# A change to a kernel

A Trainium2 kernel in Tile for eight cores. Each change is traced through the code before it is run; then its result is given, and at the end why.

## The inputs

From the reference program:

~~~python
kernel_name = 'mk_seq_postln_d1_jaxref_r4_a18bfd'
~~~

The reference program's inputs, by name, type and shape, before any split over the cores:

~~~text
L0_attn_x: bfloat16 [4, 1024, 256]
L0_attn_Wq_down: bfloat16 [256, 1024]
L0_attn_Wk_down: bfloat16 [256, 1024]
L0_attn_Wv_down: bfloat16 [256, 1024]
L0_attn_Wq_up_c: bfloat16 [64, 8]
L0_attn_Wq_up_e: bfloat16 [64, 8]
L0_attn_Wk_up_c: bfloat16 [64, 8]
L0_attn_Wk_up_e: bfloat16 [64, 8]
L0_attn_Wv_up: bfloat16 [64, 16]
L0_attn_Wc: bfloat16 [256, 256]
L0_ffn_router_w: bfloat16 [8, 256]
L0_ffn_router_b: bfloat16 [8]
L0_ffn_temperature: bfloat16 [1]
L0_ffn_wg: bfloat16 [8, 256, 512]
L0_ffn_wp: bfloat16 [8, 256, 512]
L0_ffn_wo: bfloat16 [8, 512, 256]
~~~

## The kernel

This version passes the check below. Parts that the changes do not touch are left out, as marked.

~~~python
import math
import ml_dtypes
import numpy as np
import concourse.bass as bass
from concourse import mybir
F32 = mybir.dt.float32
BF16 = mybir.dt.bfloat16
F32R = mybir.dt.float32r
I32 = mybir.dt.int32
AF = mybir.ActivationFunctionType
ALU = mybir.AluOpType
AX = mybir.AxisListType
D_LO = 4.0e-31
D_HI = 1.0e36
def input_shard_spec():
    return {}
def _tables():
    inv = 1.0 / 10000.0 ** (np.arange(0, 8, 2, dtype=np.float32) / np.float32(8.0))
    inv8 = np.concatenate([inv, inv]).astype(np.float32)
    t = np.arange(1024, dtype=np.float32)
    ang = t[:, None] * inv8[None, :]
    sgn = np.where(np.arange(8) % 2 == 0, -1.0, 1.0).astype(np.float32)
    cs = np.concatenate([np.cos(ang), np.sin(ang) * sgn], 1).astype(np.float32)
    ident = np.eye(128, dtype=np.float32)
# ... lines 25 to 28 left out
    par = []
# ... lines 30 to 33 left out
    par = np.stack(par, 0)
    fb = np.concatenate([np.tile(t[None, :], (128, 1)), np.arange(128)[:, None]], 1)
    return ident.astype(ml_dtypes.bfloat16), par.astype(np.float32), fb.astype(np.float32)
def _plain(tc, nc, ins, out_d, fb_d, env):
    wk, ident, identf, kcs, ones = env["wk"], env["ident"], env["identf"], env["kcs"], env["ones"]
# ... lines 39 to 42 left out
    ):
        def ps2(dtype=F32):
            return fbp.tile([128, 1024 if dtype == F32 else 2048], dtype, name="fbps", tag="fbps")
        tab = fb.tile([128, 1025], F32, name="tab")
        nc.sync.dma_start(out=tab[:], in_=fb_d[:, :])
        ST = fb.tile([128, 48], BF16, name="fST")
        pieces = [("k_up_c", 16, 8), ("k_up_e", 24, 8), ("v_up", 32, 16), ("q_up_c", 0, 8), ("q_up_e", 8, 8)]
        for n, c0, w in pieces:
            nc.sync.dma_start(out=ST[:, c0:c0 + w], in_=ins["L0_attn_W" + n][:, :].unsqueeze(0).to_broadcast([2, 64, w]))
        WU = fb.tile([128, 3, 32], F32, name="fWU")
# ... lines 53 to 57 left out
        WCf = fb.tile([128, 2, 256], F32, name="fWC")
        nc.vector.tensor_copy(WCf[:], env["WC"][:])
        RWT = fb.tile([128, 2, 8], F32, name="fRWT")
# ... lines 61 to 64 left out
        X = fb.tile([128, 8, 256], BF16, name="fX")
        XT = fb.tile([128, 2, 1024], BF16, name="fXT")
        V8 = fb.tile([128, 8, 16, 16], F32, name="fV8")
        T4 = [h_[:].bitcast(F32).rearrange("p (g n) -> p g n", g=4) for h_ in env["H"]]
        X1 = fb.tile([128, 8, 256], F32, name="fX1")
        X1T = fb.tile([128, 2, 1024], BF16, name="fX1T")
        S8 = fb.tile([128, 8, 8], F32, name="fS8")
        GM = fb.tile([128, 8, 8], F32, name="fGM")
        MB = fb.tile([128, 1024], F32, name="fMB")
        row = fb.tile([128, 1], F32, name="frow")
        with tc.For_i(0, 4, 1) as b:
# ... lines 76 to 81 left out
            QK = fb.tile([128, 2, 8, 16, 16], F32, name="fQK", tag="fA")
            QKV = [QK[:, 0], QK[:, 1], V8[:]]
            for t, nm in enumerate("qkv"):
                wd = fb.tile([128, 2, 1024], BF16, name="fWD", tag="fWD")
                nc.sync.dma_start(out=wd[:], in_=ins["L0_attn_W%s_down" % nm].rearrange("(k p) n -> p k n", p=128))
                for m in range(8):
# ... lines 88 to 92 left out
                    lat = fb.tile([128, 1024], F32, name="flat", tag="big", bufs=2)
# ... lines 94 to 99 left out
            for t in range(2):
                for n in range(8):
                    pad = fb.tile([128, 16, 32], F32, name="fpad", tag="fpad", bufs=2)
# ... lines 103 to 106 left out
                    t2 = fb.tile([128, 16, 8], F32, name="ft2", tag="ft2", bufs=2)
# ... lines 108 to 119 left out
            with tc.For_i(0, 8, 1) as i:
                QI = fb.tile([128, 4, 128], F32, name="fQI", tag="fQI")
# ... lines 122 to 124 left out
                Y = fb.tile([128, 256], F32, name="fY", tag="fY")
                for h in range(16):
# ... lines 127 to 131 left out
                    sb = fb.tile([128, 1024], F32, name="fsb", tag="big", bufs=2)
                    nc.vector.scalar_tensor_tensor(sb[:], pS[:], 0.25, MB[:], ALU.mult, ALU.add)
                    mx = fb.tile([128, 4], F32, name="fmx", tag="fmx", bufs=2)
# ... lines 135 to 142 left out
                    PT = fb.tile([128, 1024], F32, name="fPT", tag="fPT")
# ... lines 144 to 149 left out
                def transposed(src, name, dtype=F32):
                    pt = ps2()
                    for k in range(2):
                        nc.tensor.transpose(pt[:, k * 128:(k + 1) * 128], src[:, k * 128:(k + 1) * 128], identf)
                    o = fb.tile([128, 2, 128], F32, name=name, tag=name)
                    nc.vector.tensor_copy(o[:], pt[:, 0:256].rearrange("p (k n) -> p k n", k=2))
                    return o
                YT = transposed(Y, "fYT")
# ... lines 158 to 160 left out
                pre = fb.tile([128, 256], F32, name="fpre", tag="fpre")
                nc.vector.tensor_copy(pre[:], X[:, bass.ds(i, 1), :].rearrange("p o c -> p (o c)"))
                nc.vector.tensor_tensor(pre[:], pw[:, 0:256], pre[:], ALU.add)
                x1 = fb.tile([128, 256], F32, name="fx1", tag="fx1")
# ... lines 165 to 171 left out
                sr = fb.tile([128, 8], F32, name="fsr", tag="fsr")
# ... lines 173 to 175 left out
            def sm(name, shape):
                return fb.tile([128] + shape, F32, name=name, tag=name)
# ... lines 178 to 195 left out
            for it in range(3):
                if it:
                    nc.vector.tensor_tensor(T[:], K[:], bt(V[:]), ALU.mult)
                    nc.vector.tensor_reduce(R[:], T[:], AX.X, ALU.add)
                    nc.vector.reciprocal(R[:], R[:])
                nc.vector.tensor_tensor(U[:], K[:], be(R[:]), ALU.mult)
                pc = ps2()
                nc.tensor.matmul(pc[:, 0:64], lhsT=ones[:], rhs=U[:].rearrange("p t e -> p (t e)"), start=True, stop=True)
                nc.vector.tensor_reduce(V[:], pc[:, 0:64].rearrange("p (t e) -> p e t", t=8), AX.X, ALU.add)
                nc.vector.reciprocal(V[:], V[:])
            nc.vector.tensor_tensor(U[:], U[:], bt(V[:]), ALU.mult)
            top, gs, ts = sm("ftop", [8, 8]), sm("fgs", [8]), sm("fts", [8])
            nc.vector.tensor_reduce(gs[:], U[:], AX.X, ALU.add)
            nc.vector.tensor_scalar_add(gs[:], gs[:], 1e-8)
            nc.vector.reciprocal(gs[:], gs[:])
            nc.vector.tensor_tensor(U[:], U[:], be(gs[:]), ALU.mult)
            for t in range(8):
                nc.vector.max(top[:, t, :], U[:, t, :])
            nc.vector.tensor_tensor(ts[:].unsqueeze(2), top[:, :, 0:1], top[:, :, 1:2], ALU.add)
            nc.vector.tensor_scalar_add(ts[:], ts[:], 1e-8)
            nc.vector.reciprocal(ts[:], ts[:])
            nc.vector.tensor_tensor(GM[:], U[:], top[:, :, 1:2].to_broadcast([128, 8, 8]), ALU.is_ge)
            nc.vector.tensor_tensor(GM[:], GM[:], U[:], ALU.mult)
            nc.vector.tensor_tensor(GM[:], GM[:], be(ts[:]), ALU.mult)
            WO = fb.tile([128, 4, 8, 256], BF16, name="fWO", tag="fA")
            for e in range(8):
                nc.sync.dma_start(out=WO[:, :, e, :], in_=ins["L0_ffn_wo"][e].rearrange("(k p) n -> p k n", p=128))
            with tc.For_i(0, 8, 1) as i:
                xi = fb.tile([128, 2, 128], BF16, name="fxi", tag="fxi")
                nc.vector.tensor_copy(xi[:], X1T[:, :, bass.ds(i * 128, 128)])
                gi = fb.tile([128, 8], F32, name="fgi", tag="fgi")
                nc.vector.tensor_copy(gi[:], GM[:, bass.ds(i, 1), :].rearrange("p o e -> p (o e)"))
                acc = fb.tile([128, 256], F32, name="facc", tag="facc")
                nc.vector.tensor_scalar_mul(acc[:], X1[:, bass.ds(i, 1), :].rearrange("p o c -> p (o c)"), 2.0)
                for e in range(8):
                    pg = ps2()
                    for w, W in enumerate((env["WG"], env["WP"])):
                        for f in range(4):
                            for k in range(2):
                                nc.tensor.matmul(pg[:, w * 512 + f * 128:w * 512 + (f + 1) * 128], lhsT=W[:, k, e, f * 128:(f + 1) * 128],
                                                 rhs=xi[:, k, :], start=k == 0, stop=k == 1)
                    gr = fb.tile([128, 512], BF16, name="fgr", tag="fgr", bufs=2)
                    nc.scalar.activation(gr[:], pg[:, 0:512], AF.Relu)
                    hh = fb.tile([128, 512], BF16, name="fhh", tag="fhh", bufs=2)
                    nc.vector.tensor_tensor(hh[:], pg[:, 512:1024], gr[:], ALU.mult)
                    po = ps2()
                    for f in range(4):
                        nc.tensor.matmul(po[:, 0:256], lhsT=hh[:, f * 128:(f + 1) * 128], rhs=WO[:, f, e, :], start=f == 0, stop=f == 3)
                    nc.vector.scalar_tensor_tensor(acc[:], po[:, 0:256], gi[:, e:e + 1], acc[:], ALU.mult, ALU.add)
                ob = fb.tile([128, 256], BF16, name="fob", tag="fob")
                layernorm([ob[:]], [acc[:]])
                nc.sync.dma_start(out=out_d[bass.ds(b, 1), bass.ds(i * 128, 128), :].rearrange("o n c -> (o n) c"), in_=ob[:])
def kernel(tc, ins, outs):
    nc = tc.nc
# ... lines 250 to 253 left out
    par_d = nc.inline_tensor(par_np, name="par_tab")
    x_d = ins["L0_attn_x"]
    out_d = outs[0]
    pid = nc.partition_id()
    batch = pid // 2
    par = pid % 2
    with (
        tc.sbuf_pool(name="cst", bufs=1) as cst,
        tc.sbuf_pool(name="work", bufs=2) as wk,
    ):
        nc.scalar.preload_act_table_set("natural_log_exp_and_others")
        stc = tc.sbuf_pool(name="stp", bufs=1)
        stp = stc.__enter__()
        pp = [None]
        def mm(dtype=F32):
            n = 512 if dtype == F32 else 1024
            return pp[0].tile([128, n], dtype, name="mm", tag="mm")
        mm_ctx = tc.psum_pool(name="mmp", bufs=3)
        pp[0] = mm_ctx.__enter__()
        sc_ctx = tc.psum_pool(name="sc", bufs=2)
        scp = sc_ctx.__enter__()
        acc_ctx = tc.psum_pool(name="acc", bufs=1)
        accp = acc_ctx.__enter__()
        def big(dtype=F32):
            return scp.tile([128, 1024 if dtype == F32 else 2048], dtype, name="sc", tag="sc")
        warm = cst.tile([128, 512], BF16, name="warm")
        nc.vector.memset(warm[:], 0.0)
        wps = accp.tile([128, 512], F32, name="acc", tag="acc")
        for _ in range(9):
            nc.tensor.matmul(wps[:], lhsT=warm[:, 0:128], rhs=warm[:], start=True, stop=True)
        H = [cst.tile([128, 8192], BF16, name="H%d" % t) for t in range(2)]
        X = H[0][:, 6144:8192].rearrange("p (n c) -> p n c", n=8)
        WD = {n: H[0][:, 2048 * m:2048 * (m + 1)].rearrange("p (k n) -> p k n", k=2) for m, n in enumerate("kvq")}
        KP = H[1][:].rearrange("p (g n) -> p g n", g=8)
        xb = x_d[bass.ds(batch, 1), :, :].rearrange("o (n p) c -> p (o n) c", p=128)
        identt = cst.tile([128, 128], BF16, name="identt")
        wd_src = {n: ins["L0_attn_W%s_down" % n].rearrange("(k p) n -> p k n", p=128) for n in "kvq"}
        nc.scalar.dma_start(out=identt[:], in_=ident_d[:, :])
        nc.sync.dma_start(out=WD["k"], in_=wd_src["k"])
        ident = identt[:]
        ST = stp.tile([128, 48], BF16, name="ST")
        pieces = [("k_up_c", 16, 8), ("k_up_e", 24, 8), ("v_up", 32, 16), ("q_up_c", 0, 8), ("q_up_e", 8, 8)]
        for n, c0, w in pieces:
            nc.scalar.dma_start(out=ST[:, c0:c0 + w], in_=ins["L0_attn_W" + n][:, :].unsqueeze(0).to_broadcast([2, 64, w]))
        nc.sync.dma_start(out=WD["v"], in_=wd_src["v"])
        nc.sync.dma_start(out=X[:, 0:4, :], in_=xb[:, 0:4, :])
        nc.sync.dma_start(out=WD["q"], in_=wd_src["q"])
        XQ = cst.tile([128, 4, 256], BF16, name="XQ")
        xq_src = x_d[bass.ds(batch, 1), :, :].rearrange("o (i j two) c -> two j (o i) c", i=4, two=2)
        nc.scalar.dma_start(out=XQ[:], in_=xq_src[bass.ds(par, 1), :, :, :].rearrange("o j i c -> (o j) i c"))
        part = cst.tile([128, 708], F32, name="part")
        nc.sync.dma_start(out=part[:], in_=par_d[bass.ds(par, 1), :, :].rearrange("o p n -> (o p) n"))
        maskt = part[:, 0:384]
        qcs = part[:, 384:448].rearrange("p (i c) -> p i c", i=4)
        kcs = part[:, 448:576].rearrange("p (i c) -> p i c", i=8)
        identf = part[:, 576:704]
        nc.sync.dma_start(out=X[:, 4:8, :], in_=xb[:, 4:8, :])
        WC = cst.tile([128, 2, 256], BF16, name="WC")
        nc.gpsimd.dma_start(out=WC[:], in_=ins["L0_attn_Wc"].rearrange("(k p) n -> p k n", p=128))
        RW = cst.tile([8, 256], BF16, name="RW")
        nc.gpsimd.dma_start(out=RW[:], in_=ins["L0_ffn_router_w"][:, :])
        RB = cst.tile([128, 16], BF16, name="RB")
        nc.gpsimd.dma_start(out=RB[:, 0:8], in_=ins["L0_ffn_router_b"][:].unsqueeze(0).to_broadcast([128, 8]))
        nc.gpsimd.dma_start(out=RB[:, 8:9], in_=ins["L0_ffn_temperature"][:].unsqueeze(0).to_broadcast([128, 1]))
        WG = cst.tile([128, 2, 8, 512], BF16, name="WG")
        WP = cst.tile([128, 2, 8, 512], BF16, name="WP")
        for e in range(8):
            nc.sync.dma_start(out=WG[:, :, e, :], in_=ins["L0_ffn_wg"][e].rearrange("(k p) n -> p k n", p=128))
            nc.sync.dma_start(out=WP[:, :, e, :], in_=ins["L0_ffn_wp"][e].rearrange("(k p) n -> p k n", p=128))
        WU = stp.tile([128, 3, 32], BF16, name="WU")
        nc.vector.memset(WU[:], 0.0)
        for n, c0 in ((0, 16), (1, 32), (2, 0)):
            for hh in range(2):
                sl = slice(64 * hh, 64 * hh + 64)
                nc.vector.tensor_copy(WU[sl, n, 16 * hh:16 * hh + 16], ST[sl, c0:c0 + 16])
        NT = 4
        TR = [stp.tile([128, 16, 64], BF16, name="TR%d" % r) for r in range(NT + 4)]
# ... lines 331 to 333 left out
        for i in range(4):
            nc.vector.memset(TR[NT + i][:, :, 49:64], 0.0)
            nc.vector.tensor_copy(TR[NT + i][:, :, 48:49], part[:, 704 + i:705 + i].unsqueeze(1).to_broadcast([128, 16, 1]))
        VA = stp.tile([128, 8, 16, 64], F32R, name="VA")
        for kb in range(8):
# ... lines 339 to 342 left out
        NP = 4
        Pring = [stp.tile([128, 2, 512], F32R, name="P%d" % r) for r in range(NP)]
        ones = cst.tile([128, 128], F32, name="ones")
        nc.gpsimd.memset(ones[:], 1.0)
        epsb = cst.tile([128, 1], F32, name="epsb")
        nc.gpsimd.memset(epsb[:], 1e-5)
        XT = stp.tile([128, 2, 1024], BF16, name="XT")
        XQT = stp.tile([128, 2, 512], BF16, name="XQT")
        WKV = stp.tile([128, 2, 2, 512], BF16, name="WKV")
        WQ = stp.tile([128, 2, 2, 256], BF16, name="WQ")
        QP = stp.tile([128, 8, 512], BF16, name="QP")
        KL = [(k, l) for k in range(2) for l in range(2)]
        def xt4(dst, src):
            ps = mm(BF16)
            for k in range(2):
                for n in range(4):
                    nc.tensor.transpose(ps[:, (k * 4 + n) * 128:(k * 4 + n + 1) * 128], src[:, n, k * 128:(k + 1) * 128], ident)
            nc.vector.tensor_copy(dst, ps[:].rearrange("p (k n) -> p k n", k=2))
        def fold_t(n):
            wdt = stp.tile([128, 8, 256], BF16, name="WDT" + n, tag="WDT", bufs=2)
            ps = big(BF16)
            for m in range(8):
                for k in range(2):
                    nc.tensor.transpose(ps[:, (m * 2 + k) * 128:(m * 2 + k + 1) * 128],
                                        WD[n][:, k, m * 128:(m + 1) * 128], ident)
            for q in range(2):
                eng = nc.vector.tensor_copy if q == 0 else nc.scalar.copy
                eng(wdt[:, q * 4:(q + 1) * 4, :], ps[:, q * 1024:(q + 1) * 1024].rearrange("p (m c) -> p m c", m=4))
            return wdt
        def fold_m(wdt, u, dst):
            ps = mm()
            for k in range(2):
                for m in range(8):
                    nc.tensor.matmul(ps[:, k * 256 + m * 32:k * 256 + (m + 1) * 32], lhsT=wdt[:, m, k * 128:(k + 1) * 128],
                                     rhs=WU[:, u, :], start=True, stop=True)
            p3 = ps[:].rearrange("p (k c) -> p k c", k=2)
            nc.scalar.copy(dst[:, :, 0, :], p3)
            nc.vector.tensor_tensor(dst[:, :, 1, :], p3, dst[:, :, 0, :], ALU.subtract)
        tr = [0, 0]
        def project(isq, i):
            ps = mm() if isq or i >= 4 else big()[:, 0:512]
            if isq:
                for n, (k, l) in enumerate(KL):
                    nc.tensor.matmul(ps[:, 0:256], lhsT=XQT[:, k, i * 128:(i + 1) * 128], rhs=WQ[:, k, l, :], start=n == 0, stop=n == 3)
                cs, dst = qcs[:, i, :], QP[:, :, i * 128:(i + 1) * 128]
            else:
                for n, (k, l) in enumerate(KL):
                    nc.tensor.matmul(ps[:, 0:512], lhsT=XT[:, k, i * 128:(i + 1) * 128], rhs=WKV[:, k, l, :], start=n == 0, stop=n == 3)
                cs, dst = kcs[:, i, :], KP[:, :, i * 128:(i + 1) * 128]
            yield
            src = ps[:, 0:256].rearrange("p (h d) -> p h d", h=16)
            f = wk.tile([128, 16, 16], F32, name="f32", bufs=4)
            t2 = wk.tile([128, 16, 8], F32, name="t2", bufs=4)
            nc.scalar.copy(f[:, :, 0:8], src[:, :, 0:8])
            nc.vector.tensor_tensor(f[:, :, 8:16], src[:, :, 8:16], cs[:, 0:8].unsqueeze(1).to_broadcast([128, 16, 8]), ALU.mult)
            e2 = src[:, :, 8:16].rearrange("p h (a two) -> p h a two", two=2)
            o2 = t2[:].rearrange("p h (a two) -> p h a two", two=2)
            s2 = cs[:, 8:16].rearrange("p (a two) -> p a two", two=2)
            for w in range(2):
                nc.vector.tensor_tensor(o2[:, :, :, w], e2[:, :, :, 1 - w], s2[:, :, w].unsqueeze(1).to_broadcast([128, 16, 4]), ALU.mult)
            nc.gpsimd.tensor_tensor(f[:, :, 8:16], f[:, :, 8:16], t2[:], ALU.add)
            if not isq:
                pv = ps[:, 256:512].rearrange("p (r a d) -> p r a d", a=2, d=16)
                va = VA[:, i, :, :].rearrange("p (r a) c -> p r a c", a=2)
                nc.scalar.copy(va[:, :, 0, 0:16], pv[:, :, 0, :])
                nc.scalar.copy(va[:, :, 1, 32:48], pv[:, :, 1, :])
            yield
            T = TR[NT + i] if isq else TR[tr[0] % NT]
            tr[0] += 0 if isq else 1
            lo, dup = (16, 32) if isq else (32, 16)
            his = T[:, :, 0:2 * dup].rearrange("p h (s c) -> p s h c", s=2)[:, :, :, 0:16]
            nc.scalar.copy(his, f[:].unsqueeze(1).to_broadcast([128, 2, 16, 16]))
            yield
            nc.gpsimd.tensor_tensor(T[:, :, lo:lo + 16], f[:], T[:, :, 0:16], ALU.subtract)
            yield
            ps = mm(BF16)
            for p in range(8):
                nc.tensor.transpose(ps[:, p * 128:(p + 1) * 128], T[:, 2 * p:2 * p + 2, :].rearrange("p h c -> p (h c)"), ident)
            yield
            pv = ps[:].rearrange("p (g n) -> p g n", g=8)
            tr[1] += 1
            if tr[1] % 3:
                nc.vector.tensor_copy(dst, pv)
            else:
                nc.scalar.copy(dst, pv)
            yield
        def together(gens):
            while gens:
                nxt = []
                for g_ in gens:
                    try:
                        next(g_)
                        nxt.append(g_)
                    except StopIteration:
                        pass
                gens = nxt
                yield
        def skew(gens):
            gens, active = list(gens), []
            while gens or active:
                if gens:
                    active.append(gens.pop(0))
                for g_ in list(active):
                    if next(g_, "end") == "end":
                        active.remove(g_)
                yield
        def run(gen):
            for _ in gen:
                pass
        def xq(hf):
            nc.gpsimd.tensor_copy(XQT[:, :, hf * 256:(hf + 1) * 256].unsqueeze(3),
                                  XT[:, :, hf * 512:(hf + 1) * 512].rearrange("p k (j two) -> p k j two", two=2)[:, :, :, bass.ds(par, 1)])
        wk_t = fold_t("k")
        xt4(XT[:, :, 0:512], X[:, 0:4, :])
# ... lines 457 to 465 left out
        RWT = cst.tile([128, 2, 8], BF16, name="RWT")
        ITEMP = cst.tile([128, 1], F32, name="ITEMP")
        def router_setup():
            ps = mm(BF16)
            for k in range(2):
                nc.tensor.transpose(ps[:, k * 8:(k + 1) * 8], RW[:, k * 128:(k + 1) * 128], ident[0:8, 0:8])
            nc.vector.tensor_copy(RWT[:], ps[:, 0:16].rearrange("p (k e) -> p k e", k=2))
            nc.vector.tensor_scalar_max(ITEMP[:], RB[:, 8:9], 0.1)
            nc.vector.reciprocal(ITEMP[:], ITEMP[:])
        X1 = cst.tile([128, 4, 256], F32, name="X1")
        X1T = cst.tile([128, 2, 512], BF16, name="X1T")
        S = cst.tile([128, 40], F32, name="S")
        DEN = cst.tile([128, 64], F32, name="DEN")
        def layernorm(outs_, ins_):
            n = len(outs_)
            st = wk.tile([128, n, 6], F32, name="bn%d" % n)
            mv = wk.tile([128, n, 2], F32, name="mv%d" % n)
            for j in range(n):
                nc.vector.bn_stats(st[:, j, :], ins_[j])
            for j in range(n):
                nc.vector.bn_aggr(mv[:, j, :], st[:, j, :])
            rs = wk.tile([128, n], F32, name="rs%d" % n)
            nc.scalar.activation(rs[:].unsqueeze(2), mv[:, :, 1:2], AF.Ln, bias=epsb[:])
            nc.scalar.activation(rs[:], rs[:], AF.Exp, scale=-0.5)
            for j in range(n):
                nc.vector.tensor_scalar(outs_[j], ins_[j], mv[:, j, 0:1], rs[:, j:j + 1], ALU.subtract, ALU.mult)
        def post(hf, YT):
            i0 = 2 * hf
            pss = [mm(), mm()]
            for j in range(2):
                for p in range(8):
                    nc.tensor.transpose(pss[j][:, p * 64:(p + 1) * 64], YT[:, p, j * 128:(j + 1) * 128], identf[0:64, 0:64])
            yield
            yf = wk.tile([128, 2, 256], F32, name="yf", bufs=1)
            rc = wk.tile([128, 32], F32, name="rc")
            den = DEN[:, i0 * 16:(i0 + 2) * 16]
            for j in range(2):
                av = pss[j][:].rearrange("p (h d) -> p h d", h=16)
                nc.vector.tensor_copy(den[:, j * 16:(j + 1) * 16].unsqueeze(2), av[:, :, 16:17])
                nc.vector.reciprocal(rc[:, j * 16:(j + 1) * 16], den[:, j * 16:(j + 1) * 16])
                nc.vector.tensor_tensor(yf[:, j, :].rearrange("p (h d) -> p h d", h=16), av[:, :, 0:16],
                                        rc[:, j * 16:(j + 1) * 16].unsqueeze(2).to_broadcast([128, 16, 16]), ALU.mult)
            yield
            y = wk.tile([128, 2, 2, 256], BF16, name="y", bufs=1)
            nc.scalar.copy(y[:, 0], yf[:])
            nc.vector.tensor_tensor(y[:, 1], yf[:], y[:, 0], ALU.subtract)
            yield
            ps = mm(BF16)
            for j in range(2):
                for n, (k, l) in enumerate(KL):
                    nc.tensor.transpose(ps[:, (j * 4 + n) * 128:(j * 4 + n + 1) * 128], y[:, l, j, k * 128:(k + 1) * 128], ident)
            yT = wk.tile([128, 1024], BF16, name="yT", bufs=1)
            nc.vector.tensor_copy(yT[:], ps[:])
            yield
            ps = mm()
            for j in range(2):
                for n, (k, l) in enumerate(KL):
                    nc.tensor.matmul(ps[:, j * 256:(j + 1) * 256], lhsT=yT[:, (j * 4 + n) * 128:(j * 4 + n + 1) * 128],
                                     rhs=WC[:, k, :], start=n == 0, stop=n == 3)
            pre = wk.tile([128, 2, 256], F32, name="pre", bufs=1)
            nc.vector.tensor_tensor(pre[:], ps[:].rearrange("p (j c) -> p j c", j=2), XQ[:, i0:i0 + 2, :], ALU.add)
            yield
            layernorm([X1[:, i0 + j, :] for j in range(2)], [pre[:, j, :] for j in range(2)])
            yield
            x16 = wk.tile([128, 2, 2, 256], BF16, name="x16", bufs=1)
            x1v = X1[:, i0:i0 + 2, :]
            nc.scalar.copy(x16[:, 0], x1v)
            nc.vector.tensor_tensor(x16[:, 1], x1v, x16[:, 0], ALU.subtract)
            nc.gpsimd.tensor_tensor(x1v, x1v, x1v, ALU.add)
            yield
            ps = mm(BF16)
            for l in range(2):
                for k in range(2):
                    for j in range(2):
                        n = (l * 2 + k) * 2 + j
                        nc.tensor.transpose(ps[:, n * 128:(n + 1) * 128], x16[:, l, j, k * 128:(k + 1) * 128], ident)
            nc.vector.tensor_copy(X1T[:, :, hf * 256:(hf + 1) * 256], ps[:, 0:512].rearrange("p (k n) -> p k n", k=2))
            xlT = wk.tile([128, 512], BF16, name="xlT", bufs=1)
            nc.vector.tensor_copy(xlT[:], ps[:, 512:1024])
            yield
            ps = mm()
            for j in range(2):
                for n, (k, l) in enumerate(KL):
                    lw = X1T[:, k, hf * 256 + j * 128:hf * 256 + (j + 1) * 128] if l == 0 else xlT[:, k * 256 + j * 128:k * 256 + (j + 1) * 128]
                    nc.tensor.matmul(ps[:, j * 8:(j + 1) * 8], lhsT=lw, rhs=RWT[:, k, :], start=n == 0, stop=n == 3)
            sr = S[:, i0 * 8:(i0 + 2) * 8]
            nc.vector.tensor_tensor(sr.rearrange("p (j e) -> p j e", j=2), ps[:, 0:16].rearrange("p (j e) -> p j e", j=2),
                                    RB[:, 0:8].unsqueeze(1).to_broadcast([128, 2, 8]), ALU.add)
            nc.vector.tensor_scalar_mul(sr, sr, ITEMP[:, 0:1])
            yield
        gpt = [mm]
        def gp(hf):
            for e in range(8):
                for fp in range(2):
                    pair = []
                    for W in (WG, WP):
                        ps = gpt[0]()
                        for f in range(2):
                            for k in range(2):
                                nc.tensor.matmul(ps[:, f * 256:(f + 1) * 256], lhsT=W[:, k, e, (2 * fp + f) * 128:(2 * fp + f + 1) * 128],
                                                 rhs=X1T[:, k, hf * 256:(hf + 1) * 256], start=k == 0, stop=k == 1)
                        pair.append(ps)
                    gr = wk.tile([128, 512], BF16, name="gr")
                    nc.scalar.activation(gr[:], pair[0][:], AF.Relu)
                    o = (e * 4 + 2 * fp) * 256
                    nc.vector.tensor_tensor(H[hf][:, o:o + 512], pair[1][:], gr[:], ALU.mult)
                    yield
        pr = [0]
        def attention(hf, scp, accp, YT, filler):
            c = 4 * hf
            units = [([(kb, 0) for kb in range(n, n + 2)], 0, 0) for n in range(0, c, 2)]
            units.append(([(c + 2, 128), (c, 0)], 0, 256))
            units.append(([(c + 3, 192), (c + 1, 64)], 256, 128))
            if hf:
                units = [units[0], units[2], units[3], units[1]]
            nu = len(units)
            accs = {}
            def scores(p, u):
                blocks, m0, mw = units[u]
                sc = big()[:].rearrange("p (a n) -> p a n", a=2)
                cols = 0
                offs = []
                for kb, qo in blocks:
                    for a in range(2):
                        nc.tensor.matmul(sc[:, a, cols:cols + 256 - qo], lhsT=KP[64 * a:64 * a + 64, p, kb * 128:(kb + 1) * 128],
                                         rhs=QP[64 * a:64 * a + 64, p, hf * 256 + qo:hf * 256 + 256], start=True, stop=True)
                    offs.append(cols)
                    cols += 256 - qo
                P = Pring[pr[0] % NP]
                pr[0] += 1
                nc.scalar.activation(P[:, :, 0:cols], sc[:, :, 0:cols], AF.Exp, scale=0.25)
                if mw:
                    nc.vector.tensor_tensor(P[:, :, 0:mw], P[:, :, 0:mw].bitcast(F32),
                                            maskt[:, m0:m0 + mw].unsqueeze(1).to_broadcast([128, 2, mw]), ALU.mult)
                return p, u, P, offs
            def values(p, u, P, offs):
                if u == 0:
                    accs[p] = accp.tile([128, 512], F32, name="acc", tag="acc")[0:64, :]
                acc = accs[p]
                mms = [(kb, qo, o, a) for (kb, qo), o in zip(units[u][0], offs) for a in range(2)]
                if u == 0:
                    mms.sort(key=lambda z: z[1])
                for n, (kb, qo, o, a) in enumerate(mms):
                    nc.tensor.matmul(acc[:, qo:256], lhsT=VA[:, kb, 2 * p + a, :], rhs=P[:, a, o:o + 256 - qo],
                                     start=u == 0 and n == 0, stop=u == nu - 1 and n == len(mms) - 1)
                if u == nu - 1:
                    nc.vector.tensor_copy(YT[:, p, :], acc[:, 0:256])
                if u == nu - 1 or u == nu // 2 - 1:
                    next(filler, None)
            todo = []
            for p in range(8):
                for u in range(nu):
                    todo.append(scores(p, u))
                    if len(todo) > 2:
                        values(*todo.pop(0))
            while todo:
                values(*todo.pop(0))
            return filler
        def chain(*gens):
            for g_ in gens:
                yield from g_
        if True:
            YT = [stp.tile([64, 8, 256], F32, name="YT%d" % hf, tag="YT") for hf in range(2)]
            fill = skew([project(0, 4), project(0, 5), project(1, 2), project(1, 3), project(0, 6), project(0, 7)])
            attention(0, scp, accp, YT[0], fill)
            run(fill)
            router_setup()
            fill = chain(post(0, YT[0]), gp(0))
            gpa = attention(1, scp, accp, YT[1], fill)
            post_b = post(1, YT[1])
            next(post_b)
        acc_ctx.__exit__(None, None, None)
        sc_ctx.__exit__(None, None, None)
        gp_ctx = tc.psum_pool(name="gpp", bufs=4)
        gpp = gp_ctx.__enter__()
        gpt[0] = lambda: gpp.tile([128, 512], F32, name="gp", tag="gp")
        man = tc.manual_schedule(engines={mybir.EngineType.DVE})
        man.__enter__()
        for _ in post_b:
            next(gpa, None)
        stc.__exit__(None, None, None)
        hp_ = tc.sbuf_pool(name="hp", bufs=1)
        hpool = hp_.__enter__()
        WO = hpool.tile([128, 4, 8, 256], BF16, name="WO")
        for e in range(8):
            nc.sync.dma_start(out=WO[:, :, e, :], in_=ins["L0_ffn_wo"][e].rearrange("(k p) n -> p k n", p=128))
        SX = cst.tile([128, 48], F32, name="SX")
        EV = cst.tile([128, 8, 48], F32, name="EV")
        GM = cst.tile([128, 4, 8], F32, name="GM")
        FLAG = cst.tile([1, 1], I32, name="FLAG")
        sk_ctx = tc.psum_pool(name="sk", bufs=1)
        skp = sk_ctx.__enter__()
        small = [0]
        def sm(shape):
            small[0] += 1
            return wk.tile([128] + shape, F32, name="sm%d" % small[0], bufs=1)
        def sinkhorn():
# ... lines 663 to 665 left out
            nc.vector.tensor_reduce(rm[:], s3, AX.X, ALU.max)
            nc.vector.tensor_tensor(sn, s3, rm[:].unsqueeze(2).to_broadcast([128, 4, 8]), ALU.subtract)
            nc.scalar.activation(E1[:], sn, AF.Exp)
            cm = sm([8])
            nc.vector.tensor_reduce(cm[:], sn.rearrange("p t e -> p e t"), AX.X, ALU.max)
            pc = skp.tile([128, 512], F32, name="skps", tag="skps")
            nc.tensor.transpose(pc[0:8, 0:128], cm[:], identf)
            yield
            ok, ok2 = sm([64]), sm([64])
            nc.vector.tensor_scalar(ok[:], DEN[:], D_LO, None, ALU.is_ge)
            nc.vector.tensor_scalar(ok2[:], DEN[:], D_HI, None, ALU.is_le)
            c1 = sm([8])
            nc.vector.tensor_reduce(c1[0:8, 0:1], pc[0:8, 0:128], AX.X, ALU.max)
            nc.vector.tensor_scalar_mul(c1[0:8, :], identf[0:8, 0:8], c1[0:8, 0:1])
            pb = skp.tile([128, 512], F32, name="skps", tag="skps")
            nc.tensor.matmul(pb[:, 0:8], lhsT=ones[0:8, :], rhs=c1[0:8, :], start=True, stop=True)
            nc.vector.tensor_reduce(SX[:, 32:36], E1[:], AX.X, ALU.add)
            nc.vector.reciprocal(SX[:, 32:36], SX[:, 32:36])
            nc.vector.tensor_tensor(ok[:], ok[:], ok2[:], ALU.mult)
            ok3 = sm([32])
            nc.vector.tensor_scalar(ok3[:], S[:, 0:32], 0.0, 0.0, ALU.mult, ALU.is_equal)
            nc.vector.tensor_tensor(ok[:, 0:32], ok[:, 0:32], ok3[:], ALU.mult)
            nc.vector.tensor_reduce(SX[:, 44:45], ok[:], AX.X, ALU.min)
            nc.vector.memset(SX[:, 45:48], 0.0)
            nc.vector.tensor_copy(SX[:, 36:44], pb[:, 0:8])
            yield
            with tc.collective(replica_groups=groups, shared_outs=[EV[:]], sems=1) as cc:
                (recv,) = cc.sems
                n = cc.remote_dma_broadcast_einops(EV[:], SX[:], remote_sem=recv, repeat="R p f -> S p R f")
                cc.wait_inc(recv, n, acquire=[EV[:]])
            yield
            yield
            yield
            other = nc.s_assert_within(pid + 1 - 2 * par, 0, 7)
            ev = EV[:, bass.ds(other, 1), :].rearrange("p o c -> p (o c)")
            cmx = sm([8])
            nc.vector.tensor_tensor(cmx[:], ev[:, 36:44], SX[:, 36:44], ALU.max)
            R = sm([8])
            nc.vector.tensor_copy(R[:, 4:8], ev[:, 32:36])
            nc.vector.tensor_copy(R[:, 0:4], SX[:, 32:36])
            K = sm([8, 8])
            cb = cmx[:].unsqueeze(1).to_broadcast([128, 4, 8])
            nc.vector.tensor_tensor(K[:, 0:4, :], sn, cb, ALU.subtract)
            nc.vector.tensor_tensor(K[:, 4:8, :], ev[:, 0:32].rearrange("p (t e) -> p t e", t=4), cb, ALU.subtract)
            nc.scalar.activation(K[:], K[:], AF.Exp)
            yield
            for it in range(3):
                U = sm([8, 8])
                nc.vector.tensor_tensor(U[:], K[:], R[:].unsqueeze(2).to_broadcast([128, 8, 8]), ALU.mult)
                ps = skp.tile([128, 512], F32, name="skps", tag="skps")
                nc.tensor.matmul(ps[:, 0:64], lhsT=ones[:], rhs=U[:].rearrange("p t e -> p (t e)"), start=True, stop=True)
                yield
                V = sm([8])
                nc.vector.tensor_reduce(V[:], ps[:, 0:64].rearrange("p (t e) -> p e t", t=8), AX.X, ALU.add)
                nc.vector.reciprocal(V[:], V[:])
                if it == 2:
                    break
                T = sm([8, 8])
                nc.vector.tensor_tensor(T[:], K[:], V[:].unsqueeze(1).to_broadcast([128, 8, 8]), ALU.mult)
                yield
                R = sm([8])
                nc.vector.tensor_reduce(R[:], T[:], AX.X, ALU.add)
                nc.vector.reciprocal(R[:], R[:])
            G = sm([4, 8])
            nc.vector.tensor_tensor(G[:], U[:, 0:4, :], V[:].unsqueeze(1).to_broadcast([128, 4, 8]), ALU.mult)
# ... lines 731 to 746 left out
            ps = skp.tile([128, 512], F32, name="skps", tag="skps")
# ... lines 748 to 757 left out
        OUTB = [hpool.tile([128, 256], BF16, name="OUTB%d" % t) for t in range(4)]
        EO = [hpool.tile([128, 8, 256], BF16, name="EO%d" % t) for t in range(4)]
# ... lines 760 to 779 left out
        with tc.If(nc.values_load(FLAG[0:1, 0:1], min_val=0, max_val=1) != 0):
            _plain(tc, nc, ins, out_d, fb_d, dict(cst=cst, wk=wk, ident=ident, identf=identf, kcs=kcs, WC=WC, RW=RW, RB=RB,
                                                  WG=WG, WP=WP, ones=ones, ITEMP=ITEMP, layernorm=layernorm, H=H))
~~~

## The check

Each version is built for the chip and then run in the instruction-level simulator with its race detector on. The run must end, and the outputs must be finite and agree with the reference within bounds. A version can fail by a data race, a semaphore race, a deadlock, NaN or inf, wrong values, a read of memory that it has not written, or a refusal by the build. The simulator fills memory that was never written with NaN and refuses most reads of bytes that still belong to an earlier tile. Tile gives a tile its slot at its first write; tiles of one tag take their slots in the order in which the code first writes them, while other ready work may be reordered; a deadlock over slots is found when the kernel is built. The race detector takes semaphore waits and drains, with what follows from them, as order. Queue order serves between TensorE's matmuls and transposes, except in the row-tile case below; on another engine it does not order a compute instruction's write after an earlier compute instruction's read, whatever the distance. It also counts as data races, when nothing orders them, two engines on one PSUM bank and 32-partition quadrant, reads included; two matmuls from different row tiles of one tiling mode into one bank and quadrant; and two Pool instructions in which different Q7 cores both read or both write the same 16 partitions, the cores being counted from each operand's start partition. A wait on an engine's compute instruction covers its earlier compute instructions. Most reads of SBUF or PSUM bytes last written under another tensor's name are refused, padding included.

## Change 1, to the kernel above

~~~diff
--- before.py
+++ after.py
@@ -489,38 +489,39 @@
             nc.scalar.activation(rs[:], rs[:], AF.Exp, scale=-0.5)
             for j in range(n):
                 nc.vector.tensor_scalar(outs_[j], ins_[j], mv[:, j, 0:1], rs[:, j:j + 1], ALU.subtract, ALU.mult)
+        yTs = [cst.tile([128, 8, 128], BF16, name="yT%d" % hf) for hf in range(2)]
+        def post1(hf, k, YT):
+            ps = mm()
+            for j in range(2):
+                for p in range(4):
+                    n = j * 4 + p
+                    nc.tensor.transpose(ps[:, n * 64:(n + 1) * 64], YT[:, 4 * k + p, j * 128:(j + 1) * 128], identf[0:64, 0:64])
+            yield
+            av = ps[:].rearrange("p (g d) -> p g d", g=16)
+            rc = wk.tile([128, 16], F32, name="rc")
+            den = DEN[:, hf * 32 + k * 16:hf * 32 + (k + 1) * 16]
+            nc.vector.tensor_copy(den.unsqueeze(2), av[:, :, 16:17])
+            nc.vector.reciprocal(rc[:], den)
+            yf = wk.tile([128, 16, 16], F32, name="yf")
+            nc.vector.tensor_tensor(yf[:], av[:, :, 0:16], rc[:].unsqueeze(2).to_broadcast([128, 16, 16]), ALU.mult)
+            yield
+            y = wk.tile([128, 2, 256], BF16, name="y")
+            yf2 = yf[:].rearrange("p g d -> p (g d)")
+            nc.scalar.copy(y[:, 0], yf2)
+            nc.vector.tensor_tensor(y[:, 1], yf2, y[:, 0], ALU.subtract)
+            yield
+            ps = mm(BF16)
+            for j in range(2):
+                for l in range(2):
+                    nc.tensor.transpose(ps[:, (j * 2 + l) * 128:(j * 2 + l + 1) * 128], y[:, l, j * 128:(j + 1) * 128], ident)
+            nc.vector.tensor_copy(yTs[hf][:, 4 * k:4 * k + 4, :].rearrange("p a n -> p (a n)"), ps[:, 0:512])
+            yield
         def post(hf, YT):
             i0 = 2 * hf
-            pss = [mm(), mm()]
-            for j in range(2):
-                for p in range(8):
-                    nc.tensor.transpose(pss[j][:, p * 64:(p + 1) * 64], YT[:, p, j * 128:(j + 1) * 128], identf[0:64, 0:64])
-            yield
-            yf = wk.tile([128, 2, 256], F32, name="yf", bufs=1)
-            rc = wk.tile([128, 32], F32, name="rc")
-            den = DEN[:, i0 * 16:(i0 + 2) * 16]
-            for j in range(2):
-                av = pss[j][:].rearrange("p (h d) -> p h d", h=16)
-                nc.vector.tensor_copy(den[:, j * 16:(j + 1) * 16].unsqueeze(2), av[:, :, 16:17])
-                nc.vector.reciprocal(rc[:, j * 16:(j + 1) * 16], den[:, j * 16:(j + 1) * 16])
-                nc.vector.tensor_tensor(yf[:, j, :].rearrange("p (h d) -> p h d", h=16), av[:, :, 0:16],
-                                        rc[:, j * 16:(j + 1) * 16].unsqueeze(2).to_broadcast([128, 16, 16]), ALU.mult)
-            yield
-            y = wk.tile([128, 2, 2, 256], BF16, name="y", bufs=1)
-            nc.scalar.copy(y[:, 0], yf[:])
-            nc.vector.tensor_tensor(y[:, 1], yf[:], y[:, 0], ALU.subtract)
-            yield
-            ps = mm(BF16)
-            for j in range(2):
-                for n, (k, l) in enumerate(KL):
-                    nc.tensor.transpose(ps[:, (j * 4 + n) * 128:(j * 4 + n + 1) * 128], y[:, l, j, k * 128:(k + 1) * 128], ident)
-            yT = wk.tile([128, 1024], BF16, name="yT", bufs=1)
-            nc.vector.tensor_copy(yT[:], ps[:])
-            yield
             ps = mm()
             for j in range(2):
                 for n, (k, l) in enumerate(KL):
-                    nc.tensor.matmul(ps[:, j * 256:(j + 1) * 256], lhsT=yT[:, (j * 4 + n) * 128:(j * 4 + n + 1) * 128],
+                    nc.tensor.matmul(ps[:, j * 256:(j + 1) * 256], lhsT=yTs[hf][:, k * 4 + j * 2 + l, :],
                                      rhs=WC[:, k, :], start=n == 0, stop=n == 3)
             pre = wk.tile([128, 2, 256], F32, name="pre", bufs=1)
             nc.vector.tensor_tensor(pre[:], ps[:].rearrange("p (j c) -> p j c", j=2), XQ[:, i0:i0 + 2, :], ALU.add)
@@ -532,17 +533,18 @@
             nc.scalar.copy(x16[:, 0], x1v)
             nc.vector.tensor_tensor(x16[:, 1], x1v, x16[:, 0], ALU.subtract)
             nc.gpsimd.tensor_tensor(x1v, x1v, x1v, ALU.add)
-            yield
-            ps = mm(BF16)
+            xlT = wk.tile([128, 512], BF16, name="xlT", bufs=1)
             for l in range(2):
+                ps = mm(BF16)
                 for k in range(2):
                     for j in range(2):
-                        n = (l * 2 + k) * 2 + j
+                        n = k * 2 + j
                         nc.tensor.transpose(ps[:, n * 128:(n + 1) * 128], x16[:, l, j, k * 128:(k + 1) * 128], ident)
-            nc.vector.tensor_copy(X1T[:, :, hf * 256:(hf + 1) * 256], ps[:, 0:512].rearrange("p (k n) -> p k n", k=2))
-            xlT = wk.tile([128, 512], BF16, name="xlT", bufs=1)
-            nc.vector.tensor_copy(xlT[:], ps[:, 512:1024])
-            yield
+                if l == 0:
+                    nc.vector.tensor_copy(X1T[:, :, hf * 256:(hf + 1) * 256], ps[:, 0:512].rearrange("p (k n) -> p k n", k=2))
+                else:
+                    nc.vector.tensor_copy(xlT[:], ps[:, 0:512])
+                yield
             ps = mm()
             for j in range(2):
                 for n, (k, l) in enumerate(KL):
@@ -630,9 +632,9 @@
             attention(0, scp, accp, YT[0], fill)
             run(fill)
             router_setup()
-            fill = chain(post(0, YT[0]), gp(0))
+            fill = chain(together([post1(0, 0, YT[0]), post1(0, 1, YT[0])]), post(0, YT[0]), gp(0))
             gpa = attention(1, scp, accp, YT[1], fill)
-            post_b = post(1, YT[1])
+            post_b = chain(post1(1, 1, YT[1]), post(1, YT[1]))
             next(post_b)
         acc_ctx.__exit__(None, None, None)
         sc_ctx.__exit__(None, None, None)
~~~

### Trace

1. The diff, hunk by hunk.
   - Hunk 1a adds `yTs`, two BF16 tiles [128, 8, 128] in `cst`, named yT0 and yT1 (2048 bytes per partition each).
   - Hunk 1b adds `post1(hf, k, YT)`. It takes an "mm" bank for fp32 transposes, 16 columns of `DEN`, "rc", "yf" and "y" in `wk`, then an "mm" bank in BF16 and a copy into `yTs[hf][:, 4k:4k+4, :]`.
   - Hunk 1c removes the first four stages of `post`, wk's "yT" among them. The `WC` matmul now takes lhsT from `yTs[hf][:, k * 4 + j * 2 + l, :]`.
   - Hunk 2 splits the x16 transposes by `l` over two "mm" tiles and moves `xlT` up.
   - Hunk 3 changes the calls: `together` on post1(0,0) and post1(0,1) before post(0); `chain(post1(1, 1, YT[1]), post(1, YT[1]))` for the second half.

2. Transpose indices in `post1`. The bank is 512 fp32 columns. For j=0, p=0, n=0, columns 0 to 63 take `YT[:, 4k, 0:128]`. For j=1, p=3, n=7, columns 448 to 511 take `YT[:, 4k+3, 128:256]`. The view `"p (g d) -> p g d", g=16` gives d=32 and g = 8j + 2p + a. Column 16 of each group is the denominator, and 0 to 15 are the values, as the old view with h=16 had them. Each output begins at partition 0 and spans 128, from a [64,128] input with a 64x64 identity. The geometry matches the removed code.

3. Does the new head order survive? yf flattened is 256 columns, j=0 in 0 to 127 and j=1 in 128 to 255. Within a j the 128 columns are heads 8k to 8k+7, which are channels 128k to 128k+127. The transpose of `y[:, l, j * 128:(j + 1) * 128]` lands at piece 2j+l, so slot 4k+2j+l of yTs holds channels of half k, query block j, limb l. `post` reads `k * 4 + j * 2 + l` against `WC[:, k, :]`: the same number. The mapping holds.

4. `DEN` columns. post1(0,0) writes 0 to 15, post1(0,1) 16 to 31, post1(1,0) would write 32 to 47, and post1(1,1) writes 48 to 63. The order of (j, head) differs from before, but the printed readers `tensor_scalar(ok[:], DEN[:], D_LO, ...)` and the D_HI line are elementwise and end in a min. Permutation is harmless; coverage of all 64 columns is needed, and returns in step 10.

5. YT slot. `stp` has bufs=1 and both YT tiles carry tag "YT", so YT[1] needs YT[0]'s slot at its first write. In attention(1), nu = 4, and filler advances occur at u=1 and u=3. At p=0, u=1, the first `next` runs `together` once, and both post1(0,0) and post1(0,1) emit all their transposes of YT[0]. The first copy into YT[1] comes at p=0, u=3, afterwards in code order. No cycle over the slot arises.

6. "mm" banks. Under `together` each generator holds one bank between yields, against bufs=3; the second stage copies out before the last stage allocates again. The x16 split allocates a tile, fills 512 BF16 columns (k*2+j from 0 to 3), copies them out, and yields. `xlT` is bufs=1, written in the l=1 trip and read in the router matmul; the router reads `xlT[:, k * 256 + j * 128...]`, which equals n*128. Both engines touching a bank are joined by Tile's dependencies. Scalar and vector reads of PSUM are legal, and GpSimd gets no PSUM operand here. This hunk closes.

7. Who writes yT0 before `post(0)`? `chain` exhausts `together` first. post1(0,0) writes slots 0 to 3 and post1(0,1) slots 4 to 7. All eight are written before the first `WC` matmul of hf=0 in code order. The first half closes.

8. Who writes yT1 before `post(1)`? The second-half line is `post_b = chain(post1(1, 1, YT[1]), post(1, YT[1]))`. It writes slots 4 to 7 only. Is post1(1, 0, ...) driven elsewhere? `fill` for attention(1) is `chain(together([post1(0, 0, YT[0]), post1(0, 1, YT[0])]), post(0, YT[0]), gp(0))`, with hf=0 throughout. `attention` itself only calls `next(filler, None)`. No printed line calls post1 with (1, 0), and the omitted ranges are untouched by the diff, so they cannot name a function that it introduces.

9. Following that to the read. In post(1), the trip j=0, n=0, (k,l)=(0,0) uses lhsT=`yTs[1][:, 0, :]`. n=1 uses slot 1; j=1 uses slots 2 and 3. None of these 512 columns was ever written under the name yT1; they lie in `cst`, whose tile received only slots 4 to 7. The PE reads unwritten bytes on every core and every schedule. The product goes on to `pre`, `layernorm`, X1 and S.

10. A second unwritten read follows: `DEN[:]` in `sinkhorn` covers columns 32 to 47, which only post1(1,0) would have written. Were that read let through, a value there outside `D_LO` to `D_HI` would fail the comparison, so the flag may select `_plain`, which recomputes every output. That guard would come after the reads of step 9 and does not undo them. The flag's own lines are partly left out.

11. Remaining places. The `wk` tags "yf" and "y" go from one large buffer to two half-size ones, so growth is near the yTs bytes less the old yT: small. The first `next(post_b)` emits the YT[1] transposes before `stc.__exit__`, so the lifetime of `stp` is respected.

12. Forecast. Half of yT1 is read by the second half's output-projection matmuls without a writer, with certainty on every schedule. The first event should be that read of never-written memory. No race or slot cycle was met earlier.

Verdict before the run: it reads memory that it has not written, or goes out of bounds (chance of passing: 4 in 100).

### Result

The version read memory that it had not written, or went out of bounds.

~~~text
concourse.bass_interp.WorkerFailure: Worker process crashed during simulation: 1 (exit code 1), 2 (exit code 1), 3 (exit code 1), 4 (exit code 1), 5 (exit code 1), 6 (exit code 1), 7 (exit code 1), 8 (exit code 1)
Worker 1 raised RuntimeError: Attempt to read data for sbuf tensor yT1_544 (id: 61) accessed memory that's uninitialized
(The other workers' errors are in this exception's `raised`, and on stderr.)
~~~

## Trying a fix

Step 9 found this fault: `yT1` in the message is `yTs[1]`, whose slots 0 to 3 `post(1, YT[1])` reads although only `post1(1, 1, YT[1])` ran. The missing `post1(1, 0, YT[1])` must run before that read; it also fills the `DEN` columns of step 10.

~~~diff
--- before.py
+++ after.py
@@ -635,5 +635,5 @@
             fill = chain(together([post1(0, 0, YT[0]), post1(0, 1, YT[0])]), post(0, YT[0]), gp(0))
             gpa = attention(1, scp, accp, YT[1], fill)
-            post_b = chain(post1(1, 1, YT[1]), post(1, YT[1]))
+            post_b = chain(together([post1(1, 0, YT[1]), post1(1, 1, YT[1])]), post(1, YT[1]))
             next(post_b)
         acc_ctx.__exit__(None, None, None)
~~~

Both halves now write all eight slots of `yTs[1]` and `DEN` columns 32 to 63 before `post(1, YT[1])` starts. Two "mm" banks of three are held at once, and "rc", "yf" and "y" have two slots each, as in the first half. No SBUF tile is added. `post_b` gives nine loop trips, so `gpa` reaches 15 of 16 steps, the same count as before the change. What remains is a fault hidden behind the first read. Chance of passing: 90 in 100.

The patched version passed the check.

The run confirms that driving `post1(1, 0, YT[1])` beside `post1(1, 1, YT[1])` cures the fault; the patched version was not run on a chip. The pass does not show which branch the flag chose. The patch leaves an overlap unused: `post1(1, 0, YT[1])` needs only pairs 0 to 3 of `YT[1]`, so `filler` inside `attention`, once those pairs are copied, was another place for it. The count of 15 `gp` steps agrees with the printed yields.

## Why change 1 failed

The deciding rule is the check's own ban on reading bytes that the version has not written. Before the change, one copy, `nc.vector.tensor_copy(yT[:], ps[:])`, filled the whole tile for either half, so no caller could leave a part out.

A chip would be harmed too: the code feeds whatever bytes lie there into half the contraction for the second half's rows, and selection of `_plain` cannot be relied on (not run).

The trace in hindsight. The forecast was right. Step 8 decided it by searching for a driver of `post1(1, 0, ...)`, and step 9 followed that to the read.

Step 11 holds in "growth is near the yTs bytes less the old yT: small". The two yTs add 4096 bytes per partition and the removed yT frees 2048. "y" falls from 2048 at bufs=1 to 1024 at the pool's default of two, and "yf" likewise, so both totals are unchanged. "rc" falls from 128 to 64 bytes at two, saving 128. Growth is 1920 bytes.

The second fault, `DEN` columns 32 to 47, is absent from the patched version: the added `post1(1, 0, YT[1])` writes them. Step 10's flag path rested on partly left-out lines.

To carry over. When one stage is split into per-half generators whose pieces fill one tile, list every (half, piece) pair the reader indexes and find the call that drives each, for each caller separately.
